# A change to a kernel

A Trainium2 kernel in Tile. Each change is traced through the code before it is run; then its result is given, and at the end why.

## The kernel

This version passes the check below.

~~~python
from collections import deque
from contextlib import ExitStack
import concourse.bass as bass
import concourse.tile as tile
from concourse import mybir
from concourse.bass import ts
from concourse._compat import with_exitstack
F32 = mybir.dt.float32
F32R = mybir.dt.float32r
U8 = mybir.dt.uint8
AF = mybir.ActivationFunctionType
ALU = mybir.AluOpType
PSUM = bass.MemoryType.PSUM
@with_exitstack
def lstm_ffn(ctx: ExitStack, tc: tile.TileContext, x, cond, wx_d, wh_d, b_d, k0_d, k1_d, k2_d, s0_d, s1_d, s2_d, out):
    nc = tc.nc
    P = 128
    N, T, D = x.shape
    H = cond.shape[1]
    G = 4 * H
    NQ = 4
    HQ = H // NQ
    F0 = k0_d.shape[1]
    F1 = k1_d.shape[1]
    FC0, FC1 = F0 // P, F1 // P
    SB = 16
    NB = T // SB
    TB = SB * N
    SH = 4
    GATES = (3, 0, 1, 2)
    AHEAD = 10
    X_STEPS = 21
    FIRST_CHORE = 3
    W2_STEP = 24
    WARM_UP = 8
    const = ctx.enter_context(tc.tile_pool(name="const", bufs=1))
    xpool = ctx.enter_context(tc.tile_pool(name="x", bufs=4))
    gpool = ctx.enter_context(tc.tile_pool(name="xg", bufs=26))
    apool = ctx.enter_context(tc.tile_pool(name="act", bufs=24))
    hpool = ctx.enter_context(tc.tile_pool(name="hist", bufs=2))
    cell = ctx.enter_context(tc.tile_pool(name="cell", bufs=2))
    upool = ctx.enter_context(tc.tile_pool(name="bits", bufs=4))
    ps_g = ctx.enter_context(tc.tile_pool(name="ps_g", bufs=1, space=PSUM))
    ps_f = ctx.enter_context(tc.tile_pool(name="ps_f", bufs=4, space=PSUM))
    ps_o = ctx.enter_context(tc.tile_pool(name="ps_o", bufs=2, space=PSUM))
    ctx.enter_context(tc.manual_schedule())
    def act(shape, dtype, name):
        return apool.tile(shape, dtype, tag="act", name=name)
    xq = {}
    def load_x(i, half, engines, part=slice(0, SB // 2)):
        if part.start == 0:
            xq[i, half] = xpool.tile([P, SB // 2, HQ], F32, tag="x", name=f"x{i}_{half}")
        t0 = i * SB + half * (SB // 2)
        for q in range(NQ):
            engines[q % len(engines)].dma_start(
                out=xq[i, half][q * N : (q + 1) * N, part],
                in_=x[:, t0 + part.start : t0 + part.stop, ts(q, HQ)],
            )
    bias_tile = const.tile([P, 352], F32, name="bias")
    bias = bias_tile[:, : 5 * HQ].rearrange("p (g j) -> p g j", g=5)
    wh = const.tile([P, 2, G], F32, name="wh")
    wx = const.tile([P, 2, G], F32, name="wx")
    w0 = const.tile([P, 2, F0], F32R, name="w0")
    w1 = const.tile([P, FC0, F1], F32R, name="w1")
    w2 = const.tile([P, 2, FC1, P], F32R, name="w2")
    warm = const.tile([P, 40], F32, name="warm")
    nc.vector.memset(warm, 0.0)
    idle = const.tile([P, 512], mybir.dt.bfloat16, name="idle")
    nc.vector.memset(idle, 0.0)
    def rows(t, q):
        return t[q * 32 : (q + 1) * 32]
    def load_gates(t, w_d, slots, engines, chunks=slice(0, 2)):
        w_rows = w_d.rearrange("(p b) g -> p b g", b=2)
        s0, n, g0 = slots[0], len(slots), GATES[slots[0]]
        for engine, half in zip(engines, (slice(0, P // 2), slice(P // 2, P))):
            engine.dma_start(
                out=t[half, chunks, s0 * H : (s0 + n) * H], in_=w_rows[half, chunks, g0 * H : (g0 + n) * H]
            )
    load_x(0, 0, [nc.sync, nc.scalar], slice(0, SB // 4))
    for k in range(2):
        load_gates(wx, wx_d, (2, 3), [nc.sync, nc.scalar], slice(k, k + 1))
    load_x(0, 0, [nc.sync, nc.scalar], slice(SB // 4, SB // 2))
    b_rows = b_d.rearrange("(g q j) -> q g j", g=4, q=NQ)
    for q in range(NQ):
        nc.gpsimd.dma_start(out=rows(bias, q)[:, 1:], in_=b_rows[q].partition_broadcast(N))
    nc.gpsimd.tensor_copy(bias[:, 0], bias[:, 4])
    for slot in range(2):
        load_gates(wx, wx_d, (slot,), [nc.sync, nc.scalar])
    load_x(0, 1, [nc.sync, nc.scalar])
    load_gates(wh, wh_d, (0,), [nc.sync, nc.scalar])
    load_gates(wh, wh_d, (1, 2, 3), [nc.sync, nc.scalar])
    nc.scalar.activation(warm[:, 1:2], warm[:, :1], AF.Sigmoid)
    h_first = const.tile([P, HQ], F32, name="h_first")
    nc.gpsimd.dma_start(out=h_first, in_=cond.rearrange("n (q j) -> q n j", q=NQ))
    scales = []
    for i, s_d in enumerate((s0_d, s1_d, s2_d)):
        s = const.tile([P, 1], F32, name=f"s{i}")
        nc.gpsimd.dma_start(out=s, in_=s_d.partition_broadcast(P))
        scales.append(s)
    load_x(1, 0, [nc.sync])
    load_x(1, 1, [nc.sync])
    k0_rows = k0_d.rearrange("(s p b) g -> s p b g", s=2, b=2)
    k0_bits = []
    for i in range(2):
        t = act([P, 2, F0], U8, f"k0_{i}")
        nc.sync.dma_start(out=t, in_=k0_rows[i])
        k0_bits.append(t)
    sgn2, nsgn2, nsgn = [], [], []
    for i, s in enumerate(scales[:2]):
        g2 = const.tile([P, 1], F32, name=f"sgn2_{i}")
        nc.gpsimd.tensor_scalar(g2, s, 0.0, 4.0, ALU.is_ge, ALU.mult)
        nc.gpsimd.tensor_scalar(g2, g2, -2.0, 0.0, ALU.add, ALU.add)
        gn2 = const.tile([P, 1], F32, name=f"nsgn2_{i}")
        nc.gpsimd.tensor_scalar(gn2, g2, -1.0, 0.0, ALU.mult, ALU.add)
        gn = const.tile([P, 1], F32, name=f"nsgn_{i}")
        nc.gpsimd.tensor_scalar(gn, g2, -0.5, 0.0, ALU.mult, ALU.add)
        sgn2.append(g2)
        nsgn2.append(gn2)
        nsgn.append(gn)
    total = const.tile([P, 1], F32, name="total")
    nc.gpsimd.tensor_tensor(total, scales[0], sgn2[0], ALU.mult)
    nc.gpsimd.tensor_tensor(total, total, scales[1], ALU.mult)
    nc.gpsimd.tensor_tensor(total, total, sgn2[1], ALU.mult)
    nc.gpsimd.tensor_tensor(total, total, scales[2], ALU.mult)
    minus1 = const.tile([P, 1], F32, name="minus1")
    nc.gpsimd.memset(minus1, -1.0)
    k1_rows = k1_d.rearrange("(k p) f -> k p f", p=P)
    k2_rows = k2_d.rearrange("(k p) f -> p k f", p=P)
    bits = {}
    def load_bits(i):
        if i >= FC0 + 2:
            return
        t = bits[i] = upool.tile([P, 1024], U8, tag="bits", name=f"bits{i}")
        if i < FC0:
            nc.sync.dma_start(out=t, in_=k1_rows[i])
        else:
            nc.sync.dma_start(out=t.rearrange("p (k f) -> p k f", k=4), in_=k2_rows[:, ts(i - FC0, 4), :])
    def make_w0(k, half):
        cols = ts(half, F0 // 2)
        tmp = act([P, F0 // 2], F32, f"w0t{k}{half}")
        nc.scalar.activation(tmp, k0_bits[0][:, k, cols], AF.Identity, scale=sgn2[0])
        return lambda: nc.vector.scalar_tensor_tensor(
            w0[:, k, cols], k0_bits[1][:, k, cols], nsgn2[0], tmp, ALU.mult, ALU.add
        )
    def make_w1(k):
        nc.scalar.activation(w1[:, k, :], bits[k], AF.Identity, bias=nsgn[1], scale=sgn2[1])
        load_bits(4 + k)
    def make_w2(k, m):
        nc.scalar.activation(
            w2[:, m, ts(k, 4)].rearrange("p k (q j) -> p k q j", q=NQ),
            bits[FC0 + k].rearrange("p (k q m j) -> p m k q j", k=4, q=NQ, m=2)[:, m],
            AF.Identity,
            bias=minus1,
            scale=2.0,
        )
    xT = {}
    def turn_x(i, half, part=slice(0, SB // 2)):
        if part.start == 0:
            xT[i, half] = act([P, SB // 2, 2, N], F32, f"xT{i}_{half}")
        nc.vector.transpose(
            xT[i, half][:, part], xq[i, half][:, part].rearrange("p t (j b) -> p t b j", b=2)
        )
    wx_q = wx.rearrange("p k (g q j) -> p k q g j", g=4, q=NQ)
    wh_q = wh.rearrange("p k (g q j) -> p k q g j", g=4, q=NQ)
    xg = {}
    load = [0]
    def x_part(p, t, k, slots, start):
        i, s = divmod(t, SB // 2)
        for q in range(NQ):
            nc.tensor.matmul(
                p[q * N : (q + 1) * N, t % 2, slots],
                xT[i // 2, i % 2][:, s, k, :],
                wx_q[:, k, q, slots],
                start=start,
                stop=False,
                skip_group_check=True,
            )
    def x_bank(t):
        return ps_f.tile([P, 2, 4, HQ], F32, tag="pf", name=f"px{t}")
    def evict_x(p, t):
        xg[t] = gpool.tile([P, 2, 4 * HQ], F32, tag="xg", name=f"xg{t}")
        b = bias[:, :4].rearrange("p g j -> p (g j)").unsqueeze(1).to_broadcast([P, 2, 4 * HQ])
        load[0] += 1
        nc.vector.tensor_tensor(xg[t], p.rearrange("p t g j -> p t (g j)"), b, ALU.add)
    def next_x(half):
        if half < 2 * NB:
            load[0] += 1
            turn_x(*divmod(half, 2))
            if half + 4 < 2 * NB:
                load_x(*divmod(half + 4, 2), [nc.sync])
    def x_products(t0, t1):
        for t in range(t0, t1, 2):
            p = x_bank(t)
            for s in range(2):
                for k in range(2):
                    x_part(p, t + s, k, slice(0, 4), s == 0 and k == 0)
                    if s == 1 and k == 1:
                        evict_x(p, t)
                        half, left = divmod(t + 2, SB // 2)
                        if left == SB // 4:
                            next_x(half + 1)
                    yield 2
    hist, hparts = {}, {}
    gates = [ps_g.tile([P, n, HQ], F32, tag=f"gates{n}", name=f"gates{n}") for n in (3, 1)]
    def gates_from_h(t, hT):
        for g, slots in zip(gates, (slice(0, 3), slice(3, 4))):
            for k in range(2):
                for q in range(NQ):
                    nc.tensor.matmul(
                        g[q * N : (q + 1) * N],
                        hT[:, k, :],
                        wh_q[:, k, q, slots],
                        start=False,
                        stop=(k == 1),
                        skip_group_check=True,
                    )
    def gates_from_x(t):
        x_t = xg[t // 2 * 2][:, t % 2].rearrange("p (g j) -> p g j", g=4)
        nc.scalar.copy(gates[0], x_t[:, :3])
        nc.scalar.copy(gates[1], x_t[:, 3:])
    def cell_step(t, c):
        sig = cell.tile([P, 3, HQ], F32, tag="sig", name=f"sig{t}")
        cand = cell.tile([P, HQ], F32, tag="cand", name=f"cand{t}")
        nc.scalar.activation(sig[:, 0:2, :], gates[0][:, 1:3], AF.Sigmoid)
        nc.scalar.activation(cand, gates[0][:, 0], AF.Tanh)
        nc.scalar.activation(sig[:, 2, :], gates[1][:, 0], AF.Sigmoid)
        kept = cell.tile([P, HQ], F32, tag="kept", name=f"kept{t}")
        nc.vector.tensor_mul(kept, sig[:, 1, :], c)
        new = cell.tile([P, HQ], F32, tag="new", name=f"new{t}")
        nc.vector.tensor_mul(new, sig[:, 0, :], cand)
        c = cell.tile([P, HQ], F32, tag="c", name=f"c{t}")
        nc.vector.tensor_add(c, kept, new)
        th = cell.tile([P, HQ], F32, tag="th", name=f"th{t}")
        nc.scalar.activation(th, c, AF.Tanh)
        h = cell.tile([P, HQ], F32, tag="h", name=f"h{t}")
        nc.vector.tensor_mul(
            h.rearrange("p (b j) -> p j b", b=2),
            sig[:, 2, :].rearrange("p (j b) -> p j b", b=2),
            th.rearrange("p (j b) -> p j b", b=2),
        )
        i, s = divmod(t, SH)
        if s == 0:
            hist[i] = hpool.tile([P, 2, SH * N], F32, tag="hist", name=f"hist{i}")
        hT = hist[i][:, :, ts(s, N)]
        nc.vector.transpose(hT, h.rearrange("p (b j) -> p b j", b=2))
        if t + 1 < T:
            gates_from_x(t + 1)
        return c, hT
    def split_h(i):
        b, s = divmod(i, SB // SH)
        if s == 0:
            hparts[b] = (
                hpool.tile([P, 2, TB], F32R, tag="hhi", name=f"hhi{b}"),
                hpool.tile([P, 2, TB], F32R, tag="hlo", name=f"hlo{b}"),
            )
        hi, lo = (p[:, :, ts(s, SH * N)] for p in hparts[b])
        full = hist.pop(i)
        nc.scalar.copy(hi, full)
        nc.vector.tensor_tensor(lo, full, hi, ALU.subtract)
    def evict(p, name):
        hi, lo = act([P, TB], F32R, f"{name}h"), act([P, TB], F32R, f"{name}l")
        nc.scalar.activation(hi, p, AF.Relu)
        nc.vector.scalar_tensor_tensor(lo, p, 0.0, hi, ALU.max, ALU.subtract)
        return hi, lo
    def output(b, po):
        for half in range(2):
            o = act([P, SB // 2, 2, 32], F32, f"o{b}_{half}")
            for m in range(2):
                nc.vector.transpose(
                    o[:, :, m, :], po[m][:, ts(half, TB // 2)].rearrange("p (t n) -> p t n", n=N)
                )
                yield
            o = o.rearrange("p t m j -> p t (m j)")
            nc.vector.scalar_tensor_tensor(o, o, total, xq[b, half], ALU.mult, ALU.add)
            store(b, half, o, [nc.sync])
            yield
    def store(b, half, o, engines):
        t0 = b * SB + half * (SB // 2)
        for q in range(NQ):
            engines[q % len(engines)].dma_start(
                out=out[:, t0 : t0 + SB // 2, ts(q, HQ)], in_=o[q * N : (q + 1) * N]
            )
    def last_output(b, po, m, os):
        for half in range(2):
            if m == 0:
                os.append(act([P, SB // 2, 2, 32], F32, f"o{b}_{half}"))
            nc.vector.transpose(
                os[half][:, :, m, :], po[m][:, ts(half, TB // 2)].rearrange("p (t n) -> p t n", n=N)
            )
            o, res = os[half][:, :, m, :], xq[b, half][:, :, ts(m, 32)]
            if m == 0:
                nc.scalar.activation(o, o, AF.Identity, scale=total)
                nc.gpsimd.tensor_tensor(o, o, res, ALU.add)
            else:
                nc.vector.scalar_tensor_tensor(o, o, total, res, ALU.mult, ALU.add)
                store(b, half, os[half].rearrange("p t m j -> p t (m j)"), [nc.sync, nc.scalar])
    def ffn_block(b):
        hi, lo = hparts.pop(b)
        a0 = []
        for m in range(FC0):
            p = ps_f.tile([P, TB], F32, tag="pf", name=f"p0_{b}_{m}")
            for n, (k, a) in enumerate(((0, hi), (0, lo), (1, hi), (1, lo))):
                nc.tensor.matmul(p, w0[:, k, ts(m, P)], a[:, k, :], start=(n == 0), stop=(n == 3))
                if n < 3:
                    yield 1
            a0.append(evict(p, f"a0_{b}_{m}"))
            yield 1
        for half in range(2):
            load_x(b, half, [nc.sync])
        po = [ps_o.tile([P, TB], F32, tag="po", name=f"po{b}_{m}") for m in range(2)]
        a1, os = {}, []
        def layer2(pairs):
            for m, k in pairs:
                for n in range(2):
                    nc.tensor.matmul(
                        po[m], w2[:, m, k], a1[k][n], start=(k == 0 and n == 0), stop=(k == FC1 - 1 and n == 1)
                    )
                    yield 1
                if k == FC1 - 1 and b == NB - 1:
                    last_output(b, po, m, os)
        p1 = {}
        order = [(m, k) for ks in (range(0, 6), range(6, FC0)) for m in (0, 1) for k in ks]
        order += [(m, k) for m in range(2, FC1) for k in range(FC0)]
        for m, k in order:
            if k == 0:
                p1[m] = ps_f.tile([P, TB], F32, tag="pf", name=f"p1_{b}_{m}")
            for n in range(2):
                nc.tensor.matmul(
                    p1[m],
                    w1[:, k, ts(m, P)],
                    a0[k][n],
                    start=(k == 0 and n == 0),
                    stop=(k == FC0 - 1 and n == 1),
                )
                if not (k == FC0 - 1 and n == 1):
                    yield 1
            if k == FC0 - 1:
                a1[m] = evict(p1.pop(m), f"a1_{b}_{m}")
                yield 1
                if m >= 2 and m < FC1 - 1:
                    yield from layer2([(0, m - 2), (1, m - 2)])
        last = FC1 - 1
        yield from layer2([(0, last - 2), (0, last - 1), (1, last - 2)])
        yield from layer2([(0, last), (1, last - 1), (1, last)])
        if b < NB - 1:
            outputs.append(output(b, po))
    outputs = deque()
    p_idle = ps_f.tile([P, TB], F32, tag="pf", name="p_idle")
    for g in gates:
        g = g.rearrange("p g j -> p (g j)")
        nc.tensor.matmul(g, idle[:, :P], idle[:, : g.shape[1]], start=True, stop=True)
    for n in range(WARM_UP):
        nc.tensor.matmul(p_idle, idle[:, :P], idle, start=True, stop=True)
    turn_x(0, 0, slice(0, SB // 4))
    turn_x(0, 0, slice(SB // 4, SB // 2))
    for i in range(4):
        load_bits(i)
    for half in range(2):
        load_x(2, half, [nc.sync])
    hT = const.tile([P, 2, N], F32, name="hT_first")
    c = cell.tile([P, HQ], F32, tag="c", name="c_first")
    nc.vector.memset(c, 0.0)
    banks = [x_bank(t) for t in range(0, SB // 2, 2)]
    late, early = slice(0, 2), slice(2, 4)
    for k, t in [(k, t) for t0 in (0, SB // 4) for k in range(2) for t in range(t0, t0 + SB // 4)]:
        x_part(banks[t // 2], t, k, early, t % 2 == 0 and k == 0)
    for t in range(SB // 2):
        for k in range(2):
            x_part(banks[t // 2], t, k, late, False)
        if t % 2:
            evict_x(banks[t // 2], t - 1)
        if t == 1:
            turn_x(0, 1)
    nc.vector.transpose(hT, h_first.rearrange("p (j b) -> p b j", b=2))
    for _ in x_products(SB // 2, AHEAD):
        pass
    gates_from_x(0)
    def ffn():
        for b in range(NB):
            yield from ffn_block(b)
    chores = deque()
    chores += [lambda k=k, h=h: make_w0(k, h) for k in range(2) for h in range(2)]
    chores += [lambda k=k: make_w1(k) for k in range(FC0)]
    chores2 = deque(lambda k=k, m=m: make_w2(k, m) for k in range(2) for m in range(2))
    splits, w0_parts = deque(), deque()
    work = x_products(AHEAD, T)
    total_x = (T - AHEAD) * 4
    total_ffn = (NB - 1) * (4 * FC0 + 2 * FC0 * FC1 + 4 * FC1)
    done = 0
    for t in range(T):
        load[0] = 0
        gates_from_h(t, hT)
        c, hT = cell_step(t, c)
        if t % SH == SH - 1:
            splits.append(t // SH)
        if outputs and next(outputs[0], "end") == "end":
            outputs.popleft()
        if t == X_STEPS:
            work, done = ffn(), 0
        goal = (t + 1) * total_x // X_STEPS if t < X_STEPS else (t + 1 - X_STEPS) * total_ffn // (T - X_STEPS)
        while done < goal:
            done += next(work)
        if t == X_STEPS - 1:
            next(work, None)
        if splits and (load[0] < 2 or t >= X_STEPS or t == SH * splits[0] + 2 * SH - 1):
            split_h(splits.popleft())
        else:
            if t >= FIRST_CHORE and chores:
                part = chores.popleft()()
                if part is not None:
                    w0_parts.append(part)
            elif t >= W2_STEP and chores2:
                chores2.popleft()()
            if w0_parts and load[0] < 2:
                w0_parts.popleft()()
    for n, _ in enumerate(work):
        if outputs and n % 4 == 0 and next(outputs[0], "end") == "end":
            outputs.popleft()
_INS = [
    "x", "cond_1024", "L0_cond_Wx", "L0_cond_Wh", "L0_cond_b",
    "L0_ffn_k0", "L0_ffn_k1", "L0_ffn_k2", "L0_ffn_s0", "L0_ffn_s1", "L0_ffn_s2",
]
def kernel(**inputs):
    import numpy as _np
    import concourse.bacc as _bacc
    import concourse.tile as _tile
    from concourse import mybir as _mybir
    from concourse.bass_utils import run_bass_kernel_spmd as _run
    nc = _bacc.Bacc("TRN2", target_bir_lowering=False, num_devices=1)
    arrays, args = {}, []
    for name in _INS:
        a = _np.ascontiguousarray(inputs[name])
        arrays[f"in_{name}_dram"] = a
        args.append(nc.dram_tensor(f"in_{name}_dram", a.shape, _mybir.dt.from_np(a.dtype), kind="ExternalInput").ap())
    x = inputs["x"]
    args.append(nc.dram_tensor("out_dram", x.shape, _mybir.dt.float32, kind="ExternalOutput").ap())
    with _tile.TileContext(nc) as tc:
        lstm_ffn(tc, *args)
    r = _run(nc, [arrays], core_ids=[0])
    return r.results[0]["out_dram"]
~~~

## The check

Each version is built for the chip and then run in the instruction-level simulator with its race detector on. The run must end, and the outputs must be finite and agree with the reference within bounds. A version can fail by a data race, a semaphore race, a deadlock, NaN or inf, wrong values, a read of memory that it has not written, or a refusal by the build. The simulator fills memory that was never written with NaN and refuses most reads of bytes that still belong to an earlier tile. Tile gives a tile its slot at its first write; tiles of one tag take their slots in the order in which the code first writes them, while other ready work may be reordered; a deadlock over slots is found when the kernel is built.

## Change 1, to the kernel above

~~~diff
--- before.py
+++ after.py
@@ -30,7 +30,7 @@
     GATES = (3, 0, 1, 2)
     AHEAD = 10
     X_STEPS = 21
-    FIRST_CHORE = 3
+    FIRST_CHORE = 2
     W2_STEP = 24
     WARM_UP = 8
     const = ctx.enter_context(tc.tile_pool(name="const", bufs=1))
@@ -164,6 +164,7 @@
     wh_q = wh.rearrange("p k (g q j) -> p k q g j", g=4, q=NQ)
     xg = {}
     load = [0]
+    turns = deque()
     def x_part(p, t, k, slots, start):
         i, s = divmod(t, SB // 2)
         for q in range(NQ):
@@ -197,8 +198,10 @@
                     if s == 1 and k == 1:
                         evict_x(p, t)
                         half, left = divmod(t + 2, SB // 2)
-                        if left == SB // 4:
-                            next_x(half + 1)
+                        if left == 2 and half + 1 < 2 * NB:
+                            turns.append(half + 1)
+                        if left == 6 and turns:
+                            next_x(turns.popleft())
                     yield 2
     hist, hparts = {}, {}
     gates = [ps_g.tile([P, n, HQ], F32, tag=f"gates{n}", name=f"gates{n}") for n in (3, 1)]
@@ -402,6 +405,8 @@
             done += next(work)
         if t == X_STEPS - 1:
             next(work, None)
+        if turns and load[0] < 2:
+            next_x(turns.popleft())
         if splits and (load[0] < 2 or t >= X_STEPS or t == SH * splits[0] + 2 * SH - 1):
             split_h(splits.popleft())
         else:
@@ -411,7 +416,7 @@
                     w0_parts.append(part)
             elif t >= W2_STEP and chores2:
                 chores2.popleft()()
-            if w0_parts and load[0] < 2:
+            if w0_parts and (load[0] < 2 or t == X_STEPS - 1):
                 w0_parts.popleft()()
     for n, _ in enumerate(work):
         if outputs and n % 4 == 0 and next(outputs[0], "end") == "end":
~~~

### Trace

1. The diff in its order.
 - `FIRST_CHORE` 3 → 2: the first `make_w0` moves one step earlier (scalar queue, tag "act", tile `w0`).
 - `turns = deque()`: Python state only.
 - `x_products`: the call `next_x(half + 1)` at left == 4 becomes an append at left == 2 and a pop at left == 6. This touches the tags "act" (`xT`) and "x" (reloads).
 - Main loop: `if turns and load[0] < 2: next_x(turns.popleft())` comes before the split/chore choice.
 - `w0_parts` may also be popped at t == 20.

2. Shapes. N = 32 and H = 256, so HQ = 64. `F0` and `F1` are 1024, which fits the [P, 1024] bits tile and the eight chunks. The step constants fit T = 64: `total_x` = 54·4 = 216, NB = 4, eight halves of x. With T = 128, 64 pairs would have to be stored by step 20 in 26 xg slots with about 10 released, so the passing code implies 64.

3. Is `turns` bound before use, and what does the prologue leave in it? It is created before the generator is first run. `x_products(8, 10)` handles t = 8: divmod(10, 8) = (1, 2), so 2 is appended. Nothing pops it there. The main generator starts at t = 10.

4. Work per step. The goals are 10, 20, 30, 41, 51, 61, 72, 82, 92, 102, 113, 123, 133, 144, 154, 164, 174, 185, 195, 205, 216. `done` rises by 2, and each 8 units evicts one pair. Cumulative pairs n after steps 0 to 20 are 1, 2, 3, 5, 6, 7, 9, 10, 11, 12, 14, 15, 16, 18, 19, 20, 21, 23, 24, 25, 27. Pair n has t + 2 = 10 + 2n, so left == 2 at n = 4, 8, 12, 16, 20 (n = 24 would append 8 and is refused by `half + 1 < 2 * NB`), and left == 6 at n = 2, 6, 10, and so on.

5. When is each half turned, and does any `x_part` read `xT` before that?
 - Half 2: the end of step 0 (load 1). First use is at t = 16, n = 4, beginning past done 24, in step 2.
 - Half 3: appended in step 3 (load 2, held), turned at n = 6 in step 4. First use is in n = 8, past done 56, in step 5.
 - Half 4: appended in step 6, turned at n = 10 in step 7. Used past 88, in step 8.
 - Half 5: step 9, used past 120, in step 11.
 - Half 6: step 12, used past 152, in step 14.
 - Half 7: step 15, used past 184, in step 17.
 Independently of load, the pop at left == 6 lies one pair before the half boundary, so the key exists and the transpose is written ahead of its reader.

6. Tag "x", four slots. Halves 0 to 5 are loaded in the prologue. `next_x(2)` turns half 2 and then loads half 6, and `next_x(3)` does the same for half 7. Can a sync-queue load wait for a turn that itself waits for a later sync load? Half 6 takes the slot of half 2 and half 7 that of half 3, whose transposes are written just before. Those transposes need `load_x(1, 0)` and `load_x(1, 1)`, far ahead on sync. Half 4 and half 5 wait only for the turns of halves 0 and 1, on the vector queue in the prologue. FIFO popping keeps the order 2, 3, 4, and so on. The reloads in `ffn_block` come after step 21, when all turns are written. No cycle.

7. Is `w0` complete before the first matmul at step 21? Each turn adds to `load`, so w0 parts may starve. By hand:
 - Step 2: load 1, chore w0(0,0), part popped at once.
 - Step 3: load 2, w0(0,1) queued. Split 0 is pending; its deadline is 7.
 - Step 4: load 2 (evict and turn), w0(1,0) queued.
 - Step 5: load 1, split 0.
 - Step 6: load 2, w0(1,1) queued; three are waiting.
 - Step 7: load 2, w1(0).
 - Step 8: split 1.
 - Step 9: load 2 after the turn, w1(1).
 - Step 10: load 2, w1(2).
 - Step 11: split 2.
 - Step 12: load 2 after the turn, w1(3).
 - Step 13: load 2, w1(4).
 - Step 14: load 1, w1(5), one part popped; two remain.
 - Step 15: load 2 after the turn, w1(6); split 3 is held.
 - Step 16: split 3.
 - Step 17: load 2, w1(7).
 - Step 18: load 1, one part popped; one remains.
 - Step 19: split 4.
 - Step 20: load 2, no split pending, so the else branch runs. The new clause `t == X_STEPS - 1` pops the last part.
 All four quarters of `w0` are written before step 21, with none to spare. Without the new clause the last would have remained.

8. Are the other inputs of block 0 ready? Splits 0 to 3 fill `hparts[0]` by step 16, before `hparts.pop(0)` in step 21. `w1` chunk 7 is written in step 17. `make_w2` starts at step 24 with no chores left ahead of it. Each `load_bits(4 + k)` follows the read of chunk k, so the four bits slots turn over in order.

9. Are the history tiles safe? hist has two slots. hist 2 is first written at t = 8, after `cell_step`'s transpose for that step but before that step's split, so it needs split 0, written in step 5. hist 3 starts at 12 and needs split 1 (step 8). hist 4 starts at 16 and needs split 2 (step 11). hist 5 starts at 20 and needs split 3 (step 16). Does a held split ever cross its deadline of first write? Split 3 was held only from 15 to 16. Closed.

10. Tag "act", 24 slots. Before the FFN come 2 k0 tiles, 8 `xT` and 4 `w0t`, 14 in all, so no wait arises among them even with `k0_1` and the last temporary held to step 20. The a0 evictions pass 24 during step 21 and later; every reader of the first 14 is already written by then. All these tiles take 2048 bytes per partition, so the size does not change.

11. Does the earlier `make_w0` in step 2 read unwritten bytes? It reads `k0_bits[0]` and `sgn2[0]`, both written in the prologue on sync and GpSimd under those names. The scalar queue waits for them, and neither depends on step 2. Its operands are uint8 and fp32 in SBUF, as before.

12. PSUM. `evict_x` still precedes `next_x`, the tag "pf" allocation order is unchanged, and `turn_x` touches only SBUF. `next(work, None)` after done = 216 only ends the generator and evicts nothing.

13. Weighing. The riskiest change is the postponed last w0 part, since a matmul in step 21 would read an unwritten quarter of `w0`. It is closed by `if w0_parts and (load[0] < 2 or t == X_STEPS - 1)` together with splits being empty at step 20. The next risk is a late turn, closed by `if left == 6 and turns`. No fault was found in slots, order or values; the forecast is that the version passes.

Verdict before the run: it passes the check (chance of passing: 95 in 100).

### Result

The version passed the check. It also gave the right result on a Trainium2 chip.

## Why change 1 passed

A near version read memory that it had not written, or went out of bounds:

~~~text
RuntimeError: Attempt to read data for sbuf tensor w0_90 (id: 9) accessed memory that's uninitialized
~~~

From that version to this one:

~~~diff
--- before.py
+++ after.py
@@ -31,5 +31,5 @@
     AHEAD = 10
     X_STEPS = 21
-    FIRST_CHORE = 3
+    FIRST_CHORE = 2
     W2_STEP = 24
     WARM_UP = 8
@@ -417,5 +417,5 @@
             elif t >= W2_STEP and chores2:
                 chores2.popleft()()
-            if w0_parts and load[0] < 2:
+            if w0_parts and (load[0] < 2 or t == X_STEPS - 1):
                 w0_parts.popleft()()
     for n, _ in enumerate(work):
~~~

The fragile place is `w0`. The matmuls of `ffn_block` read it from t = 21. Its four quarters are filled by the deferred lambdas in `w0_parts`, popped only in a step that does not run a split and, the clause `t == X_STEPS - 1` aside, only when `load[0] < 2`, and the `turns` logic often raises the load to 2.

In the near version chores start at t = 3. The quarters queue at t = 3, 4, 6 and 7, but pops come only at t = 14 and 18. Both quarters of k = 1 are left when t = 21 begins. In t = 21 the goal is 1 · 576 // 43 = 13 units, and the third matmul, on `w0[:, 1, ts(0, P)]`, is written before that step's pop. Tile orders a read after writes already in the program; this one has none. Hence "Attempt to read data for sbuf tensor w0_90 ... uninitialized".

In the passing version `FIRST_CHORE = 2` queues the first quarter at t = 2, where load is 1, so it pops at once. Pops follow at t = 14 and 18, and `t == X_STEPS - 1` gives the last at t = 20, with `splits` empty. All quarters precede t = 21. By the same count either edit alone would put each quarter before its first read (not run). The rule comes from the code's emission order and the message.

The trace in hindsight. The forecast was right. Step 7 decided it: recounted, pops fall at t = 2, 14, 18 and 20. Step 5's turns also recount correctly.
False: step 13, "a matmul in step 21 would read an unwritten quarter". Without the clause the remaining quarter is k = 1, upper columns, first read at m = 4, in t = 22; t = 21 has 13 units, reaches only m = 3, and pops that quarter at its end.
False: step 10, "pass 24 during step 21": three evictions there bring 14 act tiles to 20; 24 is passed in t = 22.
False: step 9, "after `cell_step`'s transpose": that transpose into `hT` is itself the first write of hist 2. The splits it names as needed are right.
Step 2 inferred T = 64 and F0 = 1024, whose shapes are not printed. The pass settles the doubts about late turns and slot cycles.

To carry over. When a change adds load to a step-driven emitter whose deferred writes run only at low load, count the pops up to the consumer's first step. Then check which part of the tile each read in that step names against the parts already written.
